# A change to a kernel

A Trainium2 kernel in raw Bass. Each change is traced through the code before it is run; then its result is given, and at the end why.

## The inputs

The reference program's inputs, by name, type and shape:

~~~text
x: float32 [4, 512, 512]
ctx_1024: float32 [4, 512, 256]
g_xattn: float32 [4]
g_ffn: float32 [4]
L0_xattn_in_proj_w: float32 [512, 256]
L0_xattn_conv_w: float32 [512, 1, 4]
L0_xattn_conv_b: float32 [512]
L0_xattn_x_proj_w: float32 [48, 512]
L0_xattn_dt_proj_w: float32 [512, 16]
L0_xattn_dt_proj_b: float32 [512]
L0_xattn_A_log: float32 [512, 16]
L0_xattn_D: float32 [512]
L0_ffn_w_gate: float32 [512, 2048]
L0_ffn_w_up: float32 [512, 2048]
L0_ffn_w_down: float32 [2048, 512]
L1_xattn_Wq: float32 [128, 256]
L1_xattn_bq: float32 [128]
L1_xattn_Wk: float32 [128, 256]
L1_xattn_bk: float32 [128]
L1_ffn_gate_w: float32 [1408, 512]
L1_ffn_up_w: float32 [1408, 512]
L1_ffn_down_w: float32 [512, 1408]
L1_ffn_gate_s: float32 [1408]
L1_ffn_up_s: float32 [1408]
L1_ffn_down_s: float32 [512]
L2_xattn_in_proj_w: float32 [512, 256]
L2_xattn_conv_w: float32 [512, 4]
L2_xattn_conv_b: float32 [512]
L2_xattn_x_proj_w: float32 [48, 512]
L2_xattn_dt_proj_w: float32 [512, 16]
L2_xattn_dt_proj_b: float32 [512]
L2_xattn_A_log: float32 [512, 16]
L2_xattn_D: float32 [512]
L2_ffn_gate_w: float32 [512, 1536]
L2_ffn_up_w: float32 [512, 1536]
L2_ffn_down_w: float32 [1536, 512]
L2_ffn_gate_scale: float32 [1536]
L2_ffn_up_scale: float32 [1536]
L2_ffn_down_scale: float32 [512]
L3_xattn_Wq: float32 [512, 2048]
L3_xattn_Wk: float32 [256, 2048]
L3_xattn_Wv: float32 [256, 2048]
L3_xattn_Wo: float32 [2048, 512]
L3_xattn_gq: float32 [128]
L3_xattn_gk: float32 [128]
L3_ffn_w1: float32 [2048, 512]
L3_ffn_b1: float32 [2048]
L3_ffn_gamma: float32 [2048]
L3_ffn_beta: float32 [2048]
L3_ffn_w2: float32 [512, 2048]
L3_ffn_b2: float32 [512]
~~~

## The kernel

This version passes the check below. Parts that the changes do not touch are left out, as marked.

~~~python
from contextlib import ExitStack
import numpy as np
import concourse.bass as bass
from concourse import mybir
P = 128
B, S, D = 4, 512, 512
CD = 256
NT = S // P
NK = D // P
CK = CD // P
EPS = 1e-5
F32 = mybir.dt.float32
# ... lines 13 to 16 left out
AX = mybir.AxisListType
DI, DS, DC, DR = 512, 16, 4, 16
# ... lines 19 to 28 stand in the diff
            names += [("in", 0, e) for e in range(NE)]
        if n == 3:
# ... lines 31 to 38 left out
            names += [("z", t) for t in range(4)]
        if n == 15 and not last:
# ... lines 41 to 47 stand in the diff
TILES = {s: sum(g) for s, g in GROUPS.items()}
TILE_COLS = 3 * D
EARLY = 8
SLOT = 4 * TILE_COLS
H, HD = 16, 128
HEAD_Q, HEAD_KV = NK * HD, CK * 2 * HD
# ... lines 54 to 78 left out
def flamingo(nc, x_d, ctx_d, small_d, rows_d, min_d, mdt_d, ffn_d, qk_d, head_d, wo_d, bit_d, out_d, stages=STAGES):
    with ExitStack() as stack:
        def sb(name, cols, dt=F32, parts=P):
            return stack.enter_context(nc.sbuf_tensor(name, [parts, cols], dt))
        def sem(name):
            return stack.enter_context(nc.semaphore(name))
# ... lines 85 to 87 left out
        ctx = sb("ctx", CK * S)
        ident = sb("ident", P)
# ... lines 90 to 99 left out
        arena = room[:, 0:arena_cols]
        ring = room[:, arena_cols:]
# ... lines 102 to 105 left out
        ps = stack.enter_context(nc.psum_tensor("ps", [P, 8, 512], F32))
        def split(buf, *pieces):
            at, out = 0, []
            for n in pieces:
                out.append(buf[:, at:at + n])
                at += n
            assert at <= buf.shape[1], (at, buf.shape)
            return out
        def t3(ap, a):
            return ap.rearrange("p (a n) -> p a n", a=a)
        ln3, lnT3, ctx3 = t3(ln[:, :], NT), t3(lnT[:, :], NK), t3(ctx[:, :], CK)
# ... lines 117 to 128 left out
        (m_h0, m_h1, m_delta, m_du, m_dA0, m_dA1, m_hT, m_zT, m_bcs, m_xd, m_cT, m_pad, m_diag, m_kctx, m_kv0, m_kv1) = split(
            arena[:, :], *[NE * S] * 8, NBC * S, S, NT * XP, NE * (S + DC - 1), NE * P, CK * S, 4 * HD, 4 * HD)
        m_kv, kctx3 = (m_kv0, m_kv1), t3(m_kctx, CK)
        m_kvw = [down_rows[:, i * HEAD_KV:(i + 1) * HEAD_KV] for i in range(2)]
        m_u, m_nd, m_e, m_w, m_u2, m_nd2 = split(ring, *[NE * S] * 6)
        m_next = ((m_u, m_nd), (m_u2, m_nd2))
        m_dA, m_h = (m_dA0, m_dA1), (m_h0, m_h1)
        m_bc = [m_bcs[:, i * S:(i + 1) * S] for i in range(NBC)]
        hT3, zT3, cT3 = t3(m_hT, NT), t3(m_zT, NT), t3(m_cT, NT)
# ... lines 138 to 143 stand in the diff
        f_sg, f_hT = (f_sg0, f_sg1), (f_hT0, f_hT1)
        rows_sb = {1: down_rows[:, 0:D], 2: down_rows[:, D:2 * D]}
        SLOT2, PIECE = GROUPS[2][0] * TILE_COLS, TILE_COLS
        (e_w, e_lnT, e_sg0, e_sg1, e_h, e_hT0, e_hT1, e_ds, e_out) = split(
            arena[:, :], TILES[2] * TILE_COLS // 2, 3 * NK * S // 2, S, S, 3 * S, 9 * S // 2, 9 * S // 2, D, D)
# ... lines 149 to 151 left out
        e_raw = [ring[:, i * SLOT2:(i + 1) * SLOT2] for i in range(2)]
# ... lines 153 to 174 left out
        def psb(bank, n=1):
# ... lines 176 to 178 left out
        x_done = sem("x_done")
        out_stored = sem("out_stored")
        ln_ready = sem("ln_ready")
        tr_done, lnT_ready = sem("tr_done"), sem("lnT_ready")
# ... lines 183 to 185 left out
        tile_filled, tile_taken = sem("tile_filled"), sem("tile_taken")
        conv_done, u_ready = sem("conv_done"), sem("u_ready")
        bc_stored = [sem("bc_stored0"), sem("bc_stored1")]
        bc_loaded = [sem(f"bc_loaded{i}") for i in range(NBC)]
        sp_exp, sp_one, sp_corrected, sp_ln = sem("sp_exp"), sem("sp_one"), sem("sp_corrected"), sem("sp_ln")
# ... lines 191 to 196 stand in the diff
        delta_ready, dA_ready, scan_done, nsum_done = (
            sem("delta_ready"), sem("dA_ready"), sem("scan_done"), sem("nsum_done"))
# ... lines 199 to 201 left out
        s_dA_ready, s_dBu_ready, s_scan_done, s_hC_ready, s_y_added = (
            sem("s_dA_ready"), sem("s_dBu_ready"), sem("s_scan_done"), sem("s_hC_ready"), sem("s_y_added"))
        g_loaded, g_z_ready, g_y_ready, g_tr = [sem("g_loaded0"), sem("g_loaded1")], sem("g_z_ready"), sem("g_y_ready"), sem("g_tr")
# ... lines 205 to 209 left out
        gate_done, up_done, sg_ready, h_ready = sem("gate_done"), sem("up_done"), sem("sg_ready"), sem("h_ready")
# ... lines 211 to 213 left out
        a_wloaded, a_qk, a_qk_ready, a_e, a_max = sem("a_wloaded"), sem("a_qk"), sem("a_qk_ready"), sem("a_e"), sem("a_max")
# ... lines 215 to 231 left out
        LNT = {1: 0, 2: 1, 3: 2, 5: 3, 6: 4}
        CTX = {0: 0, 2: 1, 6: 2}
        TILE_BASE = {0: 0, 1: B * TILES[0], 2: B * (TILES[0] + TILES[1])}
# ... lines 235 to 243 left out
        STATES = DS // 2
# ... lines 245 to 252 left out
        def kv_stashed(b, h):
            return kv_stash[bass.ds(b * (H * P) + h * P, P), :]
# ... lines 255 to 259 left out
        def batch_tiles(b, last):
            names = LAST_TILES if last else BATCH_TILES
            base = len(FIRST_TILES)
            def tile(*name):
                i = names[name]
                return b * len(BATCH_TILES) + (base + i), 4 + (base + i) % 4
            return tile
        def first_tiles(*name):
            i = FIRST_TILES[name]
            return i, 4 + i % 4
# ... lines 270 to 294 left out
        def _(sp):
            sp.dma_start(small[:, :], small_d).then_inc(small_loaded, 16)
            sp.dma_start(gates[:, 0:8], rows_d[:, 0:8].partition_broadcast(P)).then_inc(small_loaded, 16)
            sp.dma_start(ctx[:, :], ctx_d[0:P, :]).then_inc(ctx_loaded, 16)
# ... lines 299 to 304 stand in the diff
                sp.dma_start(t3(xres[:, b * NT * D:(b + 1) * NT * D], NT),
                             x_d[b * S:(b + 1) * S, :].rearrange("(t p) d -> p t d", p=P)).then_inc(x_loaded, 16)
            def load_ctx(b, used, value):
                sp.wait_ge(used, value)
                sp.dma_start(ctx[:, :], ctx_d[bass.ds(b * P, P), :]).then_inc(ctx_loaded, 16)
            def mamba(stage):
                def store_bc(m, b, xd):
                    rows = scratch[bass.ds(b * (2 * DS) + m * (B * 2 * DS), 2 * DS), :]
                    sp.wait_ge(tile_taken, xd + 1)
                    sp.dma_start(rows, m_xd[DR:XP, :]).then_inc(bc_stored[m], 16)
                store_bc(0, 0, first_tiles("x", 0)[0])
                sp.wait_ge(bc_stored[0], 16)
                sp.dma_start(m_bc[0], bc_row(0, 0, 0)).then_inc(bc_loaded[0], 16)
                def body(b, last):
                    tile = batch_tiles(b, last)
                    for n in range(DS):
                        if n:
# ... lines 322 to 330 stand in the diff
                            store_bc(1, b, tile("x", 1)[0])
                        if n == 12 and not last:
                            store_bc(0, b + 1, tile("x", 0)[0])
                        if n == 13:
                            places = [stashed(a, b) for a in range(3)]
                            sp.wait_ge(stash_ready, b + 1)
                            for place, buf in zip(places, (m_nd2, m_u2, m_zT)):
                                sp.dma_start(place, buf).then_inc(stash_stored, 16)
                    if not last:
                        row = bc_row(0, b + 1, 0)
                        sp.wait_ge(scan_done, b * DS + (DS - 1))
                        sp.dma_start(m_bc[0], row).then_inc(bc_loaded[0], 16)
                batches(sp, body)
                load_ctx(0, tile_filled, batch_tiles(B - 1, True)("in", 1, NE - 1)[0] + 1)
                sp.wait_ge(stash_stored, B * 48)
            def load_constants():
                sp.wait_ge(x_done, B)
# ... lines 348 to 353 stand in the diff
                        sp.wait_ge(g_y_ready, b - 1)
                        sp.wait_ge(g_tr, (b - 1) * NT)
                    if b == 0:
                        sp.wait_ge(s_y_stored, 2 * B * 16)
                    sp.dma_start(g_y[b % 2], stashed(2, b)).then_inc(g_loaded[b % 2], 16)
                    if b == 1:
# ... lines 360 to 365 stand in the diff
                    for g, n in enumerate(GROUPS[s]):
                        if g >= 2:
                            sp.wait_ge(up_done, b * TILES[s] + (TILE_BASE[s] + sum(GROUPS[s][:g - 1])))
                        elif not isinstance(b, int):
                            sp.wait_ge(up_done, b * TILES[s] + (TILE_BASE[s] - sum(GROUPS[s][g + 3:])))
                        elif s:
                            sp.wait_ge(up_done, TILE_BASE[s] - sum(GROUPS[s - 1][g + 3:]))
# ... lines 373 to 378 left out
                        sp.dma_start(ring_dn[g % 2][:, 0:n * D], ffn_d[s][:, at + n * 2 * D:at + n * TILE_COLS]
                                     ).then_inc(dn_loaded[g % 2], 16)
                        at += n * TILE_COLS
                body(0)
                with sp.Fori(1, B) as b:
                    body(b)
            def ffn8(stage):
# ... lines 386 to 391 stand in the diff
                    sp.dma_start(e_bit, bit_d[:, c * BIT_CHUNK:(c + 1) * BIT_CHUNK]).then_inc(b_abs_loaded, 16)
            def attention1(stage):
                def load_raw(i):
                    sp.dma_start(r_raw[i % 2], ffn_d[2][:, i * PIECE:(i + 1) * PIECE]).then_inc(r_loaded[i % 2], 16)
                sp.wait_ge(x_done, B * stage)
                load_raw(0)
                load_raw(1)
                load_ctx(1, a_qk, 2)
# ... lines 400 to 406 left out
            def attention3(stage):
                def load_queries(h, count):
                    sp.wait_ge(h_qp, count)
                    sp.dma_start(h_w[h % 2], head_d[h * P:(h + 1) * P, 0:HEAD_Q]).then_inc(h_wloaded[h % 2], 16)
                def body(b, last):
                    for h in range(H):
                        sp.wait_ge(h_pv, b * H + max(h - 1, 0))
                        sp.dma_start(h_kv[h % 2], kv_stashed(b, h)).then_inc(h_kv_loaded[h % 2], 16)
# ... lines 415 to 419 left out
                            sp.wait_ge(b_wq_ready, b * H)
                        sp.dma_start(h_bit[h % 2], bit_d[:, bass.ds(b * BIT_CHUNK + h * BIT_PIECE, BIT_PIECE)]
# ... lines 422 to 428 stand in the diff
                batches(sp, body)
# ... lines 430 to 448 left out
        def _(pool):
            nc.gpsimd.memset(ident[:, :], 0.0).then_inc(ident_ready, 1)
            pool.wait_ge(ident_ready, 1)
            nc.gpsimd.affine_select(out=ident[:, :], in_=ident[:, :], compare_op=ALU.not_equal, fill=1.0, base=0,
# ... lines 453 to 455 left out
            nc.gpsimd.tensor_copy(identb_, ident[:, :]).then_inc(ident_ready, 1)
            nc.gpsimd.memset(idle[:, :], 0.0).then_inc(ident_ready, 1)
            pool.wait_ge(ident_ready, 5)
            def wait(sem, value, count):
# ... lines 460 to 476 stand in the diff
                    pool.wait_ge(stash_stored, B * 48)
# ... lines 478 to 480 left out
                WAITS = 4 + 2 * STATES
# ... lines 482 to 488 stand in the diff
                        n = s * STATES + j
                        wait(s_dBu_ready, state(s, b, j), before + (1 + 2 * j))
                        pool.dma_start(s_B, bc_row(1, b, n)).then_inc(s_B_loaded, 16)
                        wait(s_hC_ready, state(s, b, j), before + (2 + 2 * j))
                        pool.dma_start(s_C, bc_row(1, b, DS + n)).then_inc(s_C_loaded, 16)
                    at = before + (1 + 2 * STATES)
                    if not last:
                        wait(s_dA_ready, state(s, b, STATES), at)
                        pool.dma_start(s_delta, stashed(0, b + 1)).then_inc(s_delta_loaded, 16)
                        wait(s_dBu_ready, state(s, b, STATES), at + 1)
                        pool.dma_start(s_du, stashed(1, b + 1)).then_inc(s_du_loaded, 16)
# ... lines 500 to 514 stand in the diff
            act.wait_ge(small_loaded, 32)
            nc.scalar.activation(gates[:, 8:16], gates[:, 0:8], ACT.Tanh).then_inc(gates_ready, 1)
# ... lines 517 to 519 left out
            def take_lnT(stage, b):
                for k in range(NK):
                    act.wait_ge(tr_done, (b + B * LNT[stage]) * NK + (k + 1))
                    last = nc.scalar.activation(lnT3[:, k, :], ps[:, 4 + k, :], ACT.Copy)
                last.then_inc(lnT_ready, 1)
# ... lines 525 to 533 left out
            def mamba(stage):
                alog = t3(const(("alog", 0)), NE)
                delta3, e3 = t3(m_delta, NE), t3(m_e, NE)
                def take_inproj(m, f, tile):
                    if not (isinstance(f, int) and f == 0):
                        act.wait_ge(conv_done, f)
                    for e in range(NE):
                        i, bank = tile("in", m, e)
# ... lines 542 to 549 left out
                def take_xd(f, m, b, tile):
                    i, bank = tile("x", m)
# ... lines 552 to 557 left out
                def take_c(tile):
                    for half in range(2):
                        i, bank = tile("c", half)
# ... lines 561 to 563 left out
                def take_dt(m, half, tile):
                    nd3, dtb = t3(m_next[m][1], NE), const(("dtb", m))
                    for e in (2 * half, 2 * half + 1):
                        i, bank = tile("dt", m, e)
                        act.wait_ge(tile_filled, i + 1)
                        nc.scalar.activation(e3[:, e, :], ps[:, bank, :], ACT.Abs, bias=dtb[:, e:e + 1])
                        nc.scalar.activation(nd3[:, e, :], ps[:, bank, :], ACT.Relu, bias=dtb[:, e:e + 1]
                                             ).then_inc(tile_taken, 1)
                def exp_abs(m, tile):
                    take_dt(m, 1, tile)
                    act.wait_ge(tile_taken, tile("dt", m, NE - 1)[0] + 1)
# ... lines 575 to 578 left out
                def decay(n):
                    for e in range(NE):
# ... lines 581 to 586 stand in the diff
                    for n in range(DS):
                        act.wait_ge(scan_done, b * DS + (n + 1))
                        if n + 2 < DS:
                            decay(n + 2)
                        elif not last:
                            if n + 2 == DS:
                                act.wait_ge(delta_ready, b + 2)
                            decay(n + 2 - DS)
# ... lines 595 to 625 left out
                        if n == 15:
                            act.wait_ge(stash_stored, b * 48 + 48)
                            for t in range(NT):
                                i, bank = tile("z", t)
                                act.wait_ge(tile_filled, i + 1)
                                nc.scalar.activation(zT3[:, t, :], ps[:, bank, :], ACT.Silu).then_inc(tile_taken, 1)
                        for t in range(NT):
                            i, bank = tile("h", n, t)
# ... lines 634 to 665 stand in the diff
                    act.wait_ge(x_done, B * stage)
                take_lnT(stage, 0)
                def body(b, last):
                    for t in range(T):
                        act.wait_ge(gate_done, b * T + (TILE_BASE[s] + t + 1))
                        if t >= 2:
                            act.wait_ge(h_ready, b * T + (TILE_BASE[s] + t - 1))
                        else:
                            act.wait_ge(h_ready, b * T + TILE_BASE[s])
                        scale = const(("gs", s))[:, t:t + 1] if s else 1.0
                        nc.scalar.activation(f_sg[t % 2], ps[:, 4 + 2 * (t % 2), :], ACT.Silu, scale=scale
                                             ).then_inc(sg_ready, 1)
                        for j in range(STATES):
                            if (scan_tile(T, j - 1) + 1 if j else 0) == t:
                                state_decay(s, b, j)
                    if not last:
                        act.wait_ge(up_done, (b + 1) * T + TILE_BASE[s])
                        take_lnT(stage, b + 1)
                batches(act, body)
# ... lines 685 to 691 stand in the diff
                        act.wait_ge(h_ready, b * T + (base + max(t - 1, 0)))
                        nc.scalar.activation(e_sg[t % 2], ps[:, 4 + 2 * (t % 2), :], ACT.Silu,
                                             scale=const(("gs", 2))[:, t:t + 1]).then_inc(sg_ready, 1)
                    if not last:
                        act.wait_ge(e_split, b + 1)
                        take_lnT(stage, b + 1)
                batches(act, body)
            def attention1(stage):
                P3, PT3 = t3(a_P, NT), t3(a_PT, NT)
                neg, total = stat[:, 64:68], stat[:, 68:72]
                def take_front(b):
                    act.wait_ge(a_qk, 2 * b + 1)
# ... lines 704 to 814 left out
        def _(pe):
            pe.wait_ge(ident_ready, 5)
            def transpose_ln(stage, b):
                pe.wait_ge(ln_ready, b + (B * stage + 1))
                for k in range(NK):
                    for t in range(NT):
                        last = nc.tensor.transpose(ps[:, 4 + k, t * P:(t + 1) * P], ln3[:, t, k * P:(k + 1) * P], ident[:, :])
                    last.then_inc(tr_done, 1)
            def product(out, parts, more=None):
                for i, (lhsT, rhs) in enumerate(parts):
                    last = nc.tensor.matmul(out, lhsT, rhs, start=(i == 0), stop=(i == len(parts) - 1))
                return last
            def mamba(stage):
# ... lines 828 to 831 left out
                def inproj(m, ctx_count, tile):
                    pe.wait_ge(ctx_loaded, ctx_count * 16)
                    for e in range(NE):
                        i, bank = tile("in", m, e)
                        free(i)
                        product(ps[:, bank, :], [(win[m][:, c, e * P:(e + 1) * P], ctx3[:, c, :]) for c in range(CK)]
                                ).then_inc(tile_filled, 1)
                def xproj(f, m, tile):
                    w3 = t3(m_next[m][0], NE)
                    i, bank = tile("x", m)
                    free(i)
                    pe.wait_ge(u_ready, f + 1)
                    product(ps[0:XP, bank, :], [(wxp[m][:, e, :], w3[:, e, :]) for e in range(NE)]).then_inc(tile_filled, 1)
                def turn_c(tile):
                    for half in range(2):
                        i, bank = tile("c", half)
                        for j in range(2):
                            t = 2 * half + j
# ... lines 850 to 863 stand in the diff
                            mm = product(ps[:, bank, j * 256:(j + 1) * 256],
                                         [(kctx3[:, c, t * P:(t + 1) * P], w[:, c, :]) for c in range(CK)])
                        mm.then_inc(tile_filled, 1)
                def dt(m, half, tile):
                    pe.wait_ge(tile_taken, tile("x", m)[0] + 1)
                    for e in (2 * half, 2 * half + 1):
                        i, bank = tile("dt", m, e)
                        free(i)
                        product(ps[:, bank, :], [(wdt[m][:, e * P:(e + 1) * P], m_xd[0:DR, :])]).then_inc(tile_filled, 1)
                def body(b, last):
                    tile = batch_tiles(b, last)
                    for n in range(DS):
                        h3 = t3(m_h[n % 2], NE)
                        pe.wait_ge(scan_done, b * DS + (n + 1))
                        for t in range(NT):
                            i, bank = tile("h", n, t)
                            free(i)
# ... lines 881 to 887 stand in the diff
                            pe.wait_ge(tile_taken, tile("h", n, t)[0] + 1)
                            mm = nc.tensor.matmul(ps[:, t, :], ident[:, :], hT3[:, t, :], start=(n == 0), stop=(n == DS - 1))
                        mm.then_inc(nsum_done, 1)
                        if n == 0:
                            for t in range(NT):
                                for e in range(NE):
                                    mm = nc.tensor.matmul(ps[:, t, e * P:(e + 1) * P], u3[:, e, t * P:(t + 1) * P],
                                                          diag3[:, e, :], start=False, stop=False)
                            mm.then_inc(Du_summed, 1)
# ... lines 897 to 908 left out
                        if n == 14:
                            pe.wait_ge(ln_ready, b + (B * stage + 1))
                            for k in range(NT):
                                i, bank = tile("z", k)
                                free(i)
                                for t in range(NT):
                                    mm = nc.tensor.transpose(ps[:, bank, t * P:(t + 1) * P], ln3[:, t, k * P:(k + 1) * P], ident[:, :])
                                mm.then_inc(tile_filled, 1)
                        if n == 15 and not last:
# ... lines 918 to 944 stand in the diff
                    pe.wait_ge(x_done, B * stage)
                transpose_ln(stage, 0)
                def body(b, last):
                    first = [0]
                    for n in GROUPS[s]:
                        first.append(first[-1] + n)
# ... lines 951 to 964 left out
                    def down(g):
# ... lines 966 to 975 left out
                        for t in range(NT):
                            for j in range(n):
                                mm = nc.tensor.matmul(ps[:, t, :], hT[:, j, t * P:(t + 1) * P], w[:, j, :],
# ... lines 979 to 983 left out
                    pe.wait_ge(lnT_ready, b + (B * LNT[stage] + 1))
# ... lines 985 to 988 left out
                    if not last:
                        pe.wait_ge(sg_ready, (b + 1) * T + TILE_BASE[s])
                        pe.wait_ge(h_ready, (b + 1) * T + TILE_BASE[s])
# ... lines 992 to 994 left out
            def ffn8(stage):
# ... lines 996 to 1003 stand in the diff
                        if first and g == 0:
                            pe.wait_ge(e_w_loaded, 16)
                        if first and g >= 2:
                            pe.wait_ge(w_rounded, 3 * (g + 1) - EARLY)
                        for j in range(n):
                            t = g * n + j
                            for u, (signal, left) in enumerate(((gate_done, sg_ready), (up_done, h_ready))):
# ... lines 1011 to 1015 left out
                    def down(g):
# ... lines 1017 to 1021 left out
                        for t in range(NT):
                            for j in range(n):
                                for c in range(3):
                                    mm = nc.tensor.matmul(ps[:, t, :], h_pieces[:, c, j, t * P:(t + 1) * P], w[:, j, :],
# ... lines 1026 to 1203 left out
        def _(dve):
# ... lines 1205 to 1224 left out
            def layernorm(stage, b):
                st, mv, var, rs, tmp = stat[:, 0:24], stat[:, 24:32], stat[:, 32:36], stat[:, 36:40], stat[:, 40:48]
                for t in range(NT):
                    last = v.bn_stats(st[:, 6 * t:6 * t + 6], x_tile(b, t))
                link(last)
                v.memset(stat[:, 159:160], 0.0)
                for t in range(NT):
                    last = v.bn_aggr(mv[:, 2 * t:2 * t + 2], st[:, 6 * t:6 * t + 6])
                link(last)
                link(v.tensor_scalar(var, mv.rearrange("p (t c) -> p t c", c=2)[:, :, 1], EPS, None, ALU.add))
                rsqrt(rs, var, NT, tmp)
                if stage in LNT:
                    dve.wait_ge(tr_done, (b + B * LNT[stage]) * NK)
                elif stage:
                    dve.wait_ge(g_z_ready, b)
                for t in range(NT):
                    last = v.tensor_scalar(ln3[:, t, :], x_tile(b, t), mv[:, 2 * t:2 * t + 1], rs[:, t:t + 1],
                                           ALU.subtract, ALU.mult)
                last.then_inc(ln_ready, 1)
            LN_LINKS = 3 + 11
            def add_x(stage, b, t, product):
                return v.scalar_tensor_tensor(out=x_tile(b, t), in0=product, scalar=tg(stage), in1=x_tile(b, t),
                                              op0=ALU.mult, op1=ALU.add)
# ... lines 1248 to 1271 left out
            def mamba(stage):
# ... lines 1273 to 1354 left out
                for e in range(NE):
                    ins = v.tensor_scalar(t3(m_diag, NE)[:, e, :], ident[:, :], const(("dd", 0))[:, e:e + 1], None, ALU.mult)
# ... lines 1357 to 1365 left out
                n = DS + front + 1 + LN_LINKS
                chain.batches_peeled(n + front + 1, n - 1 + LN_LINKS, body)
            def gate_mamba(stage):
                layernorm(stage, 0)
# ... lines 1370 to 1381 stand in the diff
                link(v.tensor_scalar(f_abs.bitcast(I32), f_raw.bitcast(I32), 0x7FFFFFFF, None, ALU.bitwise_and))
                v.tensor_tensor(c[:, 0:3, :], ab[:, 0:1, :].broadcast_to([P, 3, S]), ab[:, 1:4, :], ALU.is_ge)
                v.tensor_tensor(c[:, 3:5, :], ab[:, 1:2, :].broadcast_to([P, 2, S]), ab[:, 2:4, :], ALU.is_ge)
# ... lines 1385 to 1462 left out
            def ffn8(stage):
# ... lines 1464 to 1480 left out
                def body(b, first, last):
                    for g in range(4):
# ... lines 1483 to 1503 left out
                        if g == 1 and not last:
                            layernorm(stage, b + 1)
                    if not last:
                        cut_lnT(b + 1)
                    for t in range(NT):
                        dve.wait_ge(ffn_done, (b + B * 2) * NT + (t + 1))
                        link(v.tensor_tensor(e_out, ps[:, t, :], e_ds, ALU.mult))
                        ins = v.tensor_tensor(x_tile(b, t), x_tile(b, t), e_out, ALU.add)
                        if t < NT - 1:
# ... lines 1513 to 1519 stand in the diff
                body(0, True, False)
# ... lines 1521 to 1528 left out
                dve.wait_ge(x_done, B * (stage + 1))
# ... lines 1530 to 1761 left out
~~~

## The check

Each version is built for the chip and then run in the instruction-level simulator with its race detector on. The run must end, and the outputs must be finite and agree with the reference within bounds. A version can fail by a data race, a semaphore race, a deadlock, NaN or inf, wrong values, a read of memory that it has not written, or a refusal by the build. The simulator fills memory that was never written with NaN and refuses most reads of bytes that still belong to an earlier tile. The race detector takes semaphore waits and drains, with what follows from them, as order. Queue order serves between TensorE's matmuls and transposes, except in the row-tile case below; on another engine it does not order a compute instruction's write after an earlier compute instruction's read, whatever the distance. It also counts as data races, when nothing orders them, two engines on one PSUM bank and 32-partition quadrant, reads included; two matmuls from different row tiles of one tiling mode into one bank and quadrant; and two Pool instructions in which different Q7 cores both read or both write the same 16 partitions, the cores being counted from each operand's start partition. A wait on an engine's compute instruction covers its earlier compute instructions. Most reads of SBUF or PSUM bytes last written under another tensor's name are refused, padding included.

## Change 1, to the kernel above

~~~diff
--- before.py
+++ after.py
@@ -19,10 +19,16 @@
 XP = DR + 2 * DS
 NE = DI // P
 NBC = 2
+KV_HEADS, KV_LEAD = 12, 6
+def kv_slot(n, last):
+    i = n - (DS - KV_HEADS)
+    return i if 0 <= i < (KV_HEADS - KV_LEAD if last else KV_HEADS) else None
 def mamba_tiles(last):
     names = []
     for n in range(DS):
-        names += [("h", n, t) for t in range(4)] + [("kv", n, half) for half in range(2)]
+        names += [("h", n, t) for t in range(4)]
+        if kv_slot(n, last) is not None:
+            names += [("kv", kv_slot(n, last), half) for half in range(2)]
         if n == 0:
             names += [("in", 1, e) for e in range(NE)]
         if n == 2 and not last:
@@ -41,7 +47,9 @@
             names += [("c", 0), ("c", 1)]
     return {name: i for i, name in enumerate(names)}
 FIRST_TILES = {name: i for i, name in enumerate(
-    [("in", 0, e) for e in range(NE)] + [("x", 0), ("c", 0), ("c", 1)] + [("dt", 0, e) for e in range(NE)])}
+    [("in", 0, e) for e in range(NE)] + [("kv", i, half) for i in range(2) for half in range(2)]
+    + [("x", 0), ("c", 0), ("c", 1)] + [("dt", 0, e) for e in range(NE)]
+    + [("kv", i, half) for i in range(2, KV_LEAD) for half in range(2)])}
 BATCH_TILES, LAST_TILES = mamba_tiles(False), mamba_tiles(True)
 assert len(BATCH_TILES) % 4 == 0
 GROUPS = {0: (4, 4, 4, 4), 1: (3, 3, 3, 2), 2: (3, 3, 3, 3)}
@@ -138,6 +146,10 @@
         pad3 = t3(m_pad, NE)
         (g_y0, g_y1, g_z0, _, g_z1) = split(arena[:, TILES[2] * TILE_COLS // 2:], *[NE * S] * 3, 5 * S, NE * S)
         g_y, g_z = (g_y0, g_y1), (g_z0, g_z1)
+        LATE = H - KV_HEADS
+        (g_kvw, g_ctx1) = split(arena[:, 20480:23600], LATE * HEAD_KV, CK * S)
+        g_kctx = (ctx3, t3(g_ctx1, CK))
+        g_kv = [ring[:, TILE_COLS + i * 8 * HD:TILE_COLS + (i + 1) * 8 * HD] for i in range(3)]
         (f_sg0, f_sg1, f_raw, f_abs, f_cmp, f_sum, f_hT0, f_hT1, s_delta, s_du, s_y, s_dA, s_h, s_B, s_C) = split(
             arena[:, :], S, S, 4 * S, 4 * S, 3 * S, 2 * S, 4 * S, 4 * S, *[NE * S] * 5, S, S)
         f_tmp, f_ds = split(arena[:, 10 * S:15 * S], 4 * D, D)
@@ -191,6 +203,9 @@
         kvw_first, kctx_loaded = sem("kvw_first"), sem("kctx_loaded")
         kvw_loaded = [sem("kvw_loaded0"), sem("kvw_loaded1")]
         kv_stored = [sem("kv_stored0"), sem("kv_stored1")]
+        gk_loaded, gkw_loaded = [sem("gk_loaded0"), sem("gk_loaded1")], sem("gkw_loaded")
+        gk_filled, gk_taken, gk_stored = sem("gk_filled"), sem("gk_taken"), [sem(f"gk_stored{i}") for i in range(3)]
+        GK_STORES = [len(range(i, B * LATE, 3)) for i in range(3)]
         diag_ready = sem("diag_ready")
         zeros_added = sem("zeros_added")
         Du_ready, stash_ready, stash_stored, Du_summed = sem("Du_ready"), sem("stash_ready"), sem("stash_stored"), sem("Du_summed")
@@ -299,6 +314,7 @@
             for m in range(2):
                 sp.dma_start(mws[m][:, 0:MW], min_d[m * P:(m + 1) * P, :]).then_inc(mw_loaded[m], 16)
                 sp.dma_start(wdt[m], mdt_d[m * DR:(m + 1) * DR, :]).then_inc(mw_loaded[m], 16)
+            sp.dma_start(m_kctx, ctx_d[0:P, :]).then_inc(kctx_loaded, 16)
             for h in range(2):
                 sp.dma_start(m_kvw[h], head_d[h * P:(h + 1) * P, HEAD_Q:]).then_inc(kvw_first, 16)
             for b in range(B):
@@ -322,9 +338,9 @@
                             row = bc_row(0, b, n)
                             sp.wait_ge(scan_done, b * DS + (n - 1))
                             sp.dma_start(m_bc[n % NBC], row).then_inc(bc_loaded[n % NBC], 16)
-                        if n == 1:
-                            sp.wait_ge(tile_filled, tile("h", 0, 0)[0])
-                            sp.dma_start(m_kctx, ctx_d[bass.ds(b * P, P), :]).then_inc(kctx_loaded, 16)
+                        if n == 10 and not last:
+                            sp.wait_ge(tile_filled, tile("kv", KV_HEADS - KV_LEAD - 1, 1)[0] + 1)
+                            sp.dma_start(m_kctx, ctx_d[bass.ds(b * P + P, P), :]).then_inc(kctx_loaded, 16)
                         if n == 2 and not last:
                             load_ctx(b + 1, tile_filled, tile("in", 1, NE - 1)[0] + 1)
                         if n == 7:
@@ -348,6 +364,13 @@
                 sp.dma_start(a_w, qk_d).then_inc(a_wloaded, 16)
                 sp.dma_start(down_rows[:, :], rows_d[:, 8:8 + 2 * D].partition_broadcast(P)).then_inc(rows_loaded, 16)
             def gate_mamba(stage):
+                sp.wait_ge(a_qk, 2 * B)
+                sp.dma_start(ctx[:, :], ctx_d[0:P, :]).then_inc(gk_loaded[0], 16)
+                sp.wait_ge(s_y_added, 2 * B * STATES)
+                for i in range(LATE):
+                    h = KV_HEADS + i
+                    sp.dma_start(g_kvw[:, i * HEAD_KV:(i + 1) * HEAD_KV], head_d[h * P:(h + 1) * P, HEAD_Q:]
+                                 ).then_inc(gkw_loaded, 16)
                 sp.wait_ge(x_done, B * stage)
                 for b in range(B):
                     if b >= 2:
@@ -360,6 +383,11 @@
                         for parity in range(2):
                             sp.wait_ge(r_stored[parity], EARLY // 2 * 16)
                         sp.dma_start(e_w_words, w_stash).then_inc(e_w_loaded, 16)
+                    if b == 0:
+                        sp.dma_start(g_ctx1, ctx_d[P:2 * P, :]).then_inc(gk_loaded[1], 16)
+                    if b >= 2:
+                        sp.wait_ge(gk_filled, (b - 1) * LATE * 2)
+                        sp.dma_start((ctx[:, :], g_ctx1)[b % 2], ctx_d[b * P:(b + 1) * P, :]).then_inc(gk_loaded[b % 2], 16)
             def ffn(stage, s):
                 def body(b):
                     at = 0
@@ -386,6 +414,8 @@
                 sp.dma_start(e_raw[0][:, 0:PIECE], ffn_d[2][:, EARLY * PIECE:(EARLY + 1) * PIECE]).then_inc(e_loaded[0], 16)
                 sp.dma_start(e_raw[1], ffn_d[2][:, 3 * SLOT2:4 * SLOT2]).then_inc(e_loaded[1], 16)
                 sp.wait_ge(w_rounded, TILES[2] - EARLY)
+                for i in range(3):
+                    sp.wait_ge(gk_stored[i], GK_STORES[i] * 16)
                 for c in range(B):
                     if c:
                         sp.wait_ge(b_wabs, c)
@@ -422,7 +452,9 @@
                                      ).then_inc(b_wloaded[h % 2], 16)
                 sp.wait_ge(x_done, B * stage)
                 for parity in range(2):
-                    sp.wait_ge(kv_stored[parity], B * H * 16)
+                    sp.wait_ge(kv_stored[parity], B * KV_HEADS * 16)
+                for i in range(3):
+                    sp.wait_ge(gk_stored[i], GK_STORES[i] * 16)
                 for h in range(2):
                     sp.dma_start(h_w[h], head_d[h * P:(h + 1) * P, 0:HEAD_Q]).then_inc(h_wloaded[h], 16)
                 sp.dma_start(wo3, wo_d.rearrange("(h p) n -> p h n", p=P)).then_inc(h_wo_loaded, 16)
@@ -460,17 +492,28 @@
                 pool.wait_ge(sem, value)
                 pool.wait_ge(zeros_added, count)
                 nc.gpsimd.tensor_tensor(idle[:, :], idle[:, :], idle[:, :], ALU.add).then_inc(zeros_added, 1)
-            KV_WAITS = 2 * H
+            KV_FIRST, KV_WAITS = 2 * KV_LEAD, 2 * KV_HEADS
+            KV_ALL = KV_WAITS * B
+            def store_unit(place, index, count, next_head, i):
+                for half in range(2):
+                    wait(tile_taken, index[half] + 1, count + half)
+                    pool.dma_start(place[:, half * 4 * HD:(half + 1) * 4 * HD], m_kv[half]).then_inc(kv_stored[half], 16)
+                if next_head is not None:
+                    pool.dma_start(m_kvw[i % 2], head_d[next_head * P:(next_head + 1) * P, HEAD_Q:]
+                                   ).then_inc(kvw_loaded[i % 2], 16)
             def store_kv(b, last):
                 tile = batch_tiles(b, last)
-                for h in range(H):
-                    for half in range(2):
-                        wait(tile_taken, tile("kv", h, half)[0] + 1, b * KV_WAITS + (2 * h + half))
-                        pool.dma_start(kv_stashed(b, h)[:, half * 4 * HD:(half + 1) * 4 * HD], m_kv[half]
-                                       ).then_inc(kv_stored[half], 16)
-                    if h + 2 < H or not last:
-                        h2 = (h + 2) % H
-                        pool.dma_start(m_kvw[h % 2], head_d[h2 * P:(h2 + 1) * P, HEAD_Q:]).then_inc(kvw_loaded[h % 2], 16)
+                slots = KV_HEADS - KV_LEAD if last else KV_HEADS
+                for i in range(slots):
+                    h = (KV_LEAD + i) % KV_HEADS
+                    place = kv_stashed(b + (1 if i >= KV_HEADS - KV_LEAD else 0), h)
+                    store_unit(place, [tile("kv", i, half)[0] for half in range(2)],
+                               b * KV_WAITS + (KV_FIRST + 2 * i),
+                               None if last and i + 2 >= slots else (h + 2) % KV_HEADS, i)
+            def store_late(k):
+                b, h = k // LATE, KV_HEADS + k % LATE
+                wait(gk_taken, 2 * k + 2, KV_ALL + 2 * (B * (4 + 2 * STATES) - 2) + k)
+                pool.dma_start(kv_stashed(b, h), g_kv[k % 3]).then_inc(gk_stored[k % 3], 16)
             def feed_states(stage, s):
                 pool.wait_ge(x_done, B * stage)
                 if s == 0:
@@ -482,7 +525,7 @@
                 pool.dma_start(s_delta, stashed(0, 0)).then_inc(s_delta_loaded, 16)
                 pool.dma_start(s_du, stashed(1, 0)).then_inc(s_du_loaded, 16)
                 def body(b, last):
-                    before = b * WAITS + (s * (B * WAITS - 2) + B * KV_WAITS)
+                    before = b * WAITS + (s * (B * WAITS - 2) + KV_ALL)
                     wait(s_y_stored, b * 16 + s * B * 16, before)
                     pool.dma_start(s_y, stashed(2, b)).then_inc(s_y_loaded, 16)
                     for j in range(STATES):
@@ -500,15 +543,23 @@
                     wait(s_y_added, state(s, b, STATES), at + (0 if last else 2))
                     pool.dma_start(stashed(2, b), s_y).then_inc(s_y_stored, 16)
                 batches(pool, body)
+            for i in range(KV_LEAD):
+                store_unit(kv_stashed(0, i), [first_tiles("kv", i, half)[0] for half in range(2)], 2 * i,
+                           (i + 2) % KV_HEADS, i)
             batches(pool, store_kv)
             for half in range(2):
-                pool.wait_ge(kv_stored[half], B * H * 16)
+                pool.wait_ge(kv_stored[half], B * KV_HEADS * 16)
             if stages > 1:
                 feed_states(1, 0)
             if stages > 3:
                 feed_states(3, 1)
+                for k in range(B * LATE):
+                    store_late(k)
             if stages > 1:
                 pool.wait_ge(s_y_stored, B * 16 * (2 if stages > 3 else 1))
+            if stages > 3:
+                for i in range(3):
+                    pool.wait_ge(gk_stored[i], GK_STORES[i] * 16)
         @block.scalar
         def _(act):
             chain = Chain(act, act_chain)
@@ -581,6 +632,12 @@
                         last_a = nc.scalar.activation(t3(m_dA[n % 2], NE)[:, e, 1:], delta3[:, e, 1:], ACT.Exp,
                                                       scale=alog[:, e, n:n + 1])
                     last_a.then_inc(dA_ready, 1)
+                def take_kv(slot, stored, tile):
+                    for half in range(2):
+                        i, bank = tile("kv", slot, half)
+                        act.wait_ge(kv_stored[half], stored)
+                        act.wait_ge(tile_filled, i + 1)
+                        nc.scalar.activation(m_kv[half], ps[:, bank, :], ACT.Copy).then_inc(tile_taken, 1)
                 def body(b, last):
                     front_b, front_a = 2 * b + 1, 2 * b + 2
                     tile = batch_tiles(b, last)
@@ -634,32 +691,55 @@
                             act.wait_ge(tile_filled, i + 1)
                             nc.scalar.activation(hT3[:, t, :], ps[:, bank, :], ACT.Copy,
                                                  scale=cT3[:, t, DR + DS + n:DR + DS + n + 1]).then_inc(tile_taken, 1)
-                        for half in range(2):
-                            i, bank = tile("kv", n, half)
-                            act.wait_ge(kv_stored[half], b * (H * 16) + n * 16)
-                            act.wait_ge(tile_filled, i + 1)
-                            nc.scalar.activation(m_kv[half], ps[:, bank, :], ACT.Copy).then_inc(tile_taken, 1)
+                        slot = kv_slot(n, last)
+                        if slot is not None:
+                            take_kv(slot, b * (KV_HEADS * 16) + (KV_LEAD + slot) * 16, tile)
                     if not last:
                         take_c(tile)
                         act.wait_ge(tile_taken, tile("c", 1)[0] + 1)
                 take_inproj(0, 0, first_tiles)
+                take_kv(0, 0, first_tiles)
                 silu_u(0, 0)
+                take_kv(1, 16, first_tiles)
                 take_xd(0, 0, 0, first_tiles)
                 take_c(first_tiles)
                 take_dt(0, 0, first_tiles)
                 exp_abs(0, first_tiles)
+                take_kv(2, 32, first_tiles)
                 ln_w(0)
                 act.wait_ge(tile_taken, first_tiles("c", 1)[0] + 1)
+                take_kv(3, 48, first_tiles)
+                take_kv(4, 64, first_tiles)
                 act.wait_ge(delta_ready, 1)
                 decay(0)
                 decay(1)
+                take_kv(5, 80, first_tiles)
                 batches(act, body)
             def gate_mamba(stage):
-                for b in range(B):
+                def gate(b):
                     if b >= 2:
                         act.wait_ge(g_y_ready, b - 1)
                     act.wait_ge(ln_ready, B * stage + b + 1)
                     nc.scalar.activation(g_z[b % 2], ln[:, :], ACT.Silu).then_inc(g_z_ready, 1)
+                def units(first, last):
+                    for k in range(first, last):
+                        if k >= 3:
+                            act.wait_ge(gk_stored[k % 3], k // 3 * 16)
+                        for half in range(2):
+                            act.wait_ge(gk_filled, 2 * k + half + 1)
+                            nc.scalar.activation(g_kv[k % 3][:, half * 4 * HD:(half + 1) * 4 * HD],
+                                                 ps[:, 4 + 2 * (k % 2) + half, :], ACT.Copy).then_inc(gk_taken, 1)
+                units(0, 1)
+                gate(0)
+                units(1, 2)
+                gate(1)
+                units(2, 5)
+                gate(2)
+                units(5, 9)
+                gate(3)
+                units(9, 13)
+                take_lnT(stage + 1, 0)
+                units(13, B * LATE)
             def ffn(stage, s):
                 T = TILES[s]
                 if s:
@@ -685,7 +765,6 @@
             def ffn8(stage):
                 T, base = TILES[2], TILE_BASE[2]
                 act.wait_ge(x_done, B * stage)
-                take_lnT(stage, 0)
                 def body(b, last):
                     for t in range(T):
                         act.wait_ge(gate_done, b * T + (base + t + 1))
@@ -850,14 +929,15 @@
                             mm = nc.tensor.transpose(ps[:, bank, j * XP:(j + 1) * XP], m_xd[0:XP, t * P:(t + 1) * P],
                                                      ident[0:XP, 0:XP])
                         mm.then_inc(tile_filled, 1)
-                def keys_values(b, h, tile):
-                    w = t3(m_kvw[h % 2], CK)
-                    if h == 0:
-                        pe.wait_ge(kctx_loaded, b * 16 + 16)
+                def keys_values(slot, ctx_count, weights, tile):
+                    w = t3(m_kvw[slot % 2], CK)
+                    pe.wait_ge(kctx_loaded, ctx_count * 16)
+                    if isinstance(weights, int) and weights == 0:
                         pe.wait_ge(kvw_first, 32)
-                    pe.wait_ge(kvw_loaded[h % 2], b * (H // 2 * 16) + h // 2 * 16)
+                    else:
+                        pe.wait_ge(kvw_loaded[slot % 2], weights * 16)
                     for half in range(2):
-                        i, bank = tile("kv", h, half)
+                        i, bank = tile("kv", slot, half)
                         free(i)
                         for j in range(2):
                             t = 2 * half + j
@@ -881,7 +961,10 @@
                             for e in range(NE):
                                 mm = nc.tensor.transpose(ps[:, bank, e * P:(e + 1) * P], h3[:, e, t * P:(t + 1) * P], ident[:, :])
                             mm.then_inc(tile_filled, 1)
-                        keys_values(b, n, tile)
+                        slot = kv_slot(n, last)
+                        if slot is not None:
+                            keys_values(slot, b + (2 if slot >= KV_HEADS - KV_LEAD else 1),
+                                        b * (KV_HEADS // 2) + (KV_LEAD + slot) // 2, tile)
                         if n == 0:
                             pe.wait_ge(y_ready, b)
                         for t in range(NT):
@@ -918,27 +1001,57 @@
                             turn_c(tile)
                 pe.wait_ge(mw_loaded[0], 32)
                 inproj(0, 1, first_tiles)
+                for i in range(2):
+                    keys_values(i, 1, i // 2, first_tiles)
                 xproj(0, 0, first_tiles)
                 pe.wait_ge(tile_taken, first_tiles("c", 1)[0] - 3)
                 pe.wait_ge(tile_taken, first_tiles("x", 0)[0] + 1)
                 turn_c(first_tiles)
                 dt(0, 0, first_tiles)
                 dt(0, 1, first_tiles)
+                for i in range(2, KV_LEAD):
+                    keys_values(i, 1, i // 2, first_tiles)
                 pe.wait_ge(diag_ready, 1)
                 batches(pe, body)
-                pe.wait_ge(tile_taken, batch_tiles(B - 1, True)("kv", DS - 1, 1)[0] + 1)
+                pe.wait_ge(tile_taken, batch_tiles(B - 1, True)("h", DS - 1, NT - 1)[0] + 1)
             def gate_mamba(stage):
-                for b in range(B):
+                w4 = g_kvw.rearrange("p (i c n) -> p i c n", i=LATE, c=CK)
+                def units(first, last):
+                    for k in range(first, last):
+                        b, i = divmod(k, LATE)
+                        if i == 0:
+                            pe.wait_ge(gk_loaded[b % 2], b // 2 * 16 + 16)
+                        if k >= 2:
+                            pe.wait_ge(gk_taken, 2 * k - 2)
+                        for half in range(2):
+                            for j in range(2):
+                                t = 2 * half + j
+                                mm = product(ps[:, 4 + 2 * (k % 2) + half, j * 256:(j + 1) * 256],
+                                             [(g_kctx[b % 2][:, c, t * P:(t + 1) * P], w4[:, i, c, :]) for c in range(CK)])
+                            mm.then_inc(gk_filled, 1)
+                def gate(b):
                     y3 = t3(g_y[b % 2], NE)
                     pe.wait_ge(g_y_ready, b + 1)
-                    if b < 2:
-                        pe.wait_ge(x_done, B * stage)
-                    else:
-                        pe.wait_ge(x_done, B * stage + b - 1)
+                    pe.wait_ge(x_done, B * stage + b)
                     for t in range(NT):
                         for e in range(NE):
-                            mm = nc.tensor.transpose(ps[:, 4 * (b % 2) + t, e * P:(e + 1) * P], y3[:, e, t * P:(t + 1) * P], ident[:, :])
+                            mm = nc.tensor.transpose(ps[:, t, e * P:(e + 1) * P], y3[:, e, t * P:(t + 1) * P], ident[:, :])
                         mm.then_inc(g_tr, 1)
+                pe.wait_ge(sg_ready, TILE_BASE[2])
+                pe.wait_ge(h_ready, TILE_BASE[2])
+                pe.wait_ge(gkw_loaded, LATE * 16)
+                units(0, 3)
+                gate(0)
+                units(3, 6)
+                gate(1)
+                units(6, 10)
+                gate(2)
+                units(10, 13)
+                pe.wait_ge(gk_taken, 26)
+                transpose_ln(stage + 1, 0)
+                gate(3)
+                pe.wait_ge(lnT_ready, B * LNT[stage + 1] + 1)
+                units(13, B * LATE)
             def ffn(stage, s):
                 T = TILES[s]
                 if s:
@@ -996,8 +1109,7 @@
                 T, base, n = TILES[2], TILE_BASE[2], GROUPS[2][0]
                 w5 = e_w.rearrange("p (g c) -> p g c", g=4)
                 x_pieces = e_lnT.rearrange("p (c k s) -> p c k s", c=3, k=NK)
-                pe.wait_ge(x_done, B * stage)
-                transpose_ln(stage, 0)
+                pe.wait_ge(gk_taken, 2 * B * LATE)
                 def body(b, first, last):
                     def gate_up(g):
                         w = w5[:, g, 0:n * 2 * D].rearrange("p (u k j i) -> p u k j i", u=2, k=NK, i=P)
@@ -1370,12 +1482,15 @@
                 for b in range(B):
                     if b < B - 1:
                         layernorm(stage, b + 1)
+                    else:
+                        dve.wait_ge(g_z_ready, B)
+                        layernorm(stage + 1, 0)
                     dve.wait_ge(g_loaded[b % 2], (b // 2 + 1) * 16)
                     dve.wait_ge(g_z_ready, b + 1)
                     v.tensor_tensor(g_y[b % 2], g_y[b % 2], g_z[b % 2], ALU.mult).then_inc(g_y_ready, 1)
                     for t in range(NT):
                         dve.wait_ge(g_tr, b * NT + t + 1)
-                        ins = add_x(stage, b, t, ps[:, 4 * (b % 2) + t, :])
+                        ins = add_x(stage, b, t, ps[:, t, :])
                     ins.then_inc(x_done, 1)
             def top2(raw, out):
                 ab, c, sm = t3(f_abs, 4), f_cmp.bitcast(BF16).rearrange("p (c n) -> p c n", n=S), f_sum.bitcast(BF16).rearrange("p (c n) -> p c n", n=S)
@@ -1513,7 +1628,6 @@
                             link(ins)
                     ins.then_inc(x_done, 1)
                 dve.wait_ge(x_done, B * stage)
-                layernorm(stage, 0)
                 dve.wait_ge(rows_loaded, 16)
                 v.tensor_scalar(e_ds, rows_sb[2], tg(stage), None, ALU.mult)
                 cut_lnT(0)
~~~

### Trace

1. Hunks in order.
- Names: `kv_slot`, 12 kv slots per batch at n=4..15 (last batch 6, n=4..9); `FIRST_TILES` gains 12 kv tiles.
- Views: `g_kvw`, `g_ctx1` in arena from 20480; `g_kv` in `ring`; `g_kctx`.
- Sems: `gk_loaded`, `gkw_loaded`, `gk_filled`, `gk_taken`, `gk_stored`.
- SP: `m_kctx` loaded at start and at n=10; gate loads of ctx and weights; `gk_stored` waits before `e_bit` and in attention3.
- Pool: `store_unit`, `store_late`, new `zeros_added` counts.
- ACT: `take_kv`; gate and units interleaved; `take_lnT(stage + 1, 0)` moved there.
- PE: `keys_values` arguments; gate transposes in banks 0-3, units in 4-7; `transpose_ln` moved.
- DVE: `layernorm(stage + 1, 0)` moved into gate b=3; `add_x` reads banks 0-3.

2. Tile numbers. FIRST: in 0-3, kv0 4,5, kv1 6,7, x 8, c 9,10, dt 11-14, kv2..kv5 15-22. The base goes from 11 to 23, both 3 mod 4. A full batch loses 8 tiles, so the modulo-4 assert holds. PE issues in, kv0, kv1, x, c, dt, kv2-5. ACT takes in, kv0, kv1, x, c, dt (second half inside `exp_abs`), kv2, kv3, kv4, kv5. The sequences agree. `tile_taken >= 10-3=7` before `turn_c` frees the banks of tiles 5 and 6. `free` is left out, but it takes the same index.

3. Does the front deadlock? `xproj` needs `u_ready`, which follows ACT's `take_kv(0)` and `silu_u`; PE fills kv0 before `xproj`. `take_kv(1)` needs `kv_stored >= 16`, issued by Pool after tiles 4 and 5 are taken. No cycle. kv2's tile 15 follows dt tiles that ACT has taken.

4. Units u=12b+6+slot. The weights for u are load u//2 on parity u%2: the code gives `b*6 + (6+slot)//2`. Unit 2 waits 16 on parity 0, loaded by `store_unit` i=0 after both halves are taken, so PE's reads have ended. Slot 0 of b=0 is head 6, loaded by i=4. Slot 6 is head 0 of batch b+1; `kctx_loaded` count is b+2. Last batch: slots 0..5, with loads dropped for i=4,5. Total 6+36+6=48=4*12, as `kv_stored` expects.

5. Could the n=10 `m_kctx` load overwrite data in use? It waits for kv slot 5 filled, PE's n=9. Slot 6 at n=10 waits for the new load. SP has already loaded bc 10, and scan 9 uses bc 9, so SP's wait resolves.

6. Pool counts: lead 0..11, body `b*24+12+2i`, total 96=`KV_ALL`. Each feed stage adds B*WAITS-2; late counts start at `KV_ALL + 2*(B*WAITS-2)`. They match.

7. End of mamba: the last batch has no kv at n=15; h(15,3) is its final take. Is `m_kv` still being read when state buffers overwrite it? Pool waits both `kv_stored` totals 768 before feeding the states.

8. Arena. The f split puts `s_h` at 19968-22016, `s_B` at 22016-22528, `s_C` at 22528-23040. `g_kvw` is 20480-22528, `g_ctx1` 22528-23552 (3072 of 3120 columns). SP waits `s_y_added >= 2*B*STATES`, after the last state arithmetic, before writing. The e split ends at 9216+3072+1024+1536+4608+1024=20480, so ffn8 does not touch the weights. Lines 149-151 are left out; `e_bit` waits for all `gk_stored` in any case.

9. Ring. `g_kv` spans 1536-4608. Early ffn8 loads cover `e_raw[0]` 0-1536 and `e_raw[1]` 4608-9216: disjoint. Did PE finish the old ring weights? ACT writes after `gk_filled`, from PE instructions behind ffn 3; the Trainium skill (TensorE) says matmuls complete in program order. Reuse waits `gk_stored[k%3] >= k//3*16`; totals 6,5,5 fit.

10. PSUM. Units start after `sg_ready` and `h_ready` reach 4*27=108, so banks 4-7 are released. Unit k waits `gk_taken >= 2k-2`, which is units 0..k-2. The second `start` in a bank follows a closed group, so the clearing of bits per bank described under PSUM in the Trainium skill loses nothing. Gate b waits `x_done >= 16+b` before banks 0-3 are rewritten. `transpose_ln` waits `gk_taken 26`; units 13+ wait `lnT_ready 13`.

11. Context: ctx reload at b=2 waits `gk_filled 8` (units 0-3); `g_ctx1` at b=3 waits 16 (units 4-7). Unit 8 waits `gk_loaded[0]` 32 and unit 12 `gk_loaded[1]` 32.

12. Gate deadlock run. PE units 0-2 need ACT unit 0 only. ACT gate 0, DVE `g_y_ready 1`, PE gate 0. ACT unit 1, gate 1, then units 2-4; PE units 3-5 need units 0-3 taken. PE gate 1 needs DVE b=1, with `g_z_ready 2` present. SP b=2 needs `g_tr 4` and filled 8: present. PE units 6-9 need units to 7 taken; ACT gate 2 needs `g_y_ready 1` and `ln_ready 19`, then takes 5-8. PE gate 2 needs `g_y_ready 3`, reached with ACT gate 2. SP b=3 needs `g_tr 8`, `gk_filled 16`: both before unit 12. ACT gate 3 needs `ln_ready 20`, from DVE b=2. PE reaches `gk_taken 26`, DVE gives `ln_ready 21` before `g_y_ready 4`, and PE transposes before gate 3. It completes.

13. Moved layernorm. Is x_tile(0) ordered? DVE waited `g_tr` of b=1, and PE waited `x_done 17` before it. Is `ln`, `mv` or `rs` overwritten too early? `g_z_ready 4` follows ACT's `ln_ready 20` wait, covering DVE's last reads and ACT's own. `tr_done 48` covers PE's earlier transposes.

14. PE in ffn8 loses its opening `x_done` wait. Are banks 0-3 written while `add_x` of b=3 reads? DVE still waits `x_done 20` before `cut_lnT(0)`, whose pieces PE must await before `gate_up`; the wait itself lies in left-out lines. ACT keeps its `x_done` wait, and the lnT copy is taken exactly once.

15. DRAM: heads 0-11 come from mamba, 12-15 from the late units; attention3 waits for both totals. The riskiest access is `g_kvw` over `s_h` and `s_B`, closed by `sp.wait_ge(s_y_added, 2 * B * STATES)`. No fault follows from the printed lines; the forecast is a pass, with residual risk in hidden aliases.

Verdict before the run: it passes the check (chance of passing: 79 in 100).

### Result

The version passed the check. It also gave the right result on a Trainium2 chip.

## Why change 1 passed

A near version failed with a semaphore race:

~~~text
SemaphoreRace: Activation (I-3901) waits for semaphore $132 kv_stored0 >= 784, which can be met by Pool (I-2087) (incremented it to 784) and also by Pool (I-2103) (incremented it to 816): on hardware the wait may pass after either.
~~~

From that version to this one (the hunks that bear on the fault; 4 others are left out):

~~~diff
--- before.py
+++ after.py
@@ -206,5 +205,6 @@
         kv_stored = [sem("kv_stored0"), sem("kv_stored1")]
         gk_loaded, gkw_loaded = [sem("gk_loaded0"), sem("gk_loaded1")], sem("gkw_loaded")
-        gk_filled, gk_taken = sem("gk_filled"), sem("gk_taken")
+        gk_filled, gk_taken, gk_stored = sem("gk_filled"), sem("gk_taken"), [sem(f"gk_stored{i}") for i in range(3)]
+        GK_STORES = [len(range(i, B * LATE, 3)) for i in range(3)]
         diag_ready = sem("diag_ready")
         zeros_added = sem("zeros_added")
@@ -511,8 +513,6 @@
             def store_late(k):
                 b, h = k // LATE, KV_HEADS + k % LATE
-                for half in range(2):
-                    wait(gk_taken, 2 * k + half + 1, KV_ALL + 2 * (B * (4 + 2 * STATES) - 2) + 2 * k + half)
-                    pool.dma_start(kv_stashed(b, h)[:, half * 4 * HD:(half + 1) * 4 * HD], g_kv[k % 3][half]
-                                   ).then_inc(kv_stored[half], 16)
+                wait(gk_taken, 2 * k + 2, KV_ALL + 2 * (B * (4 + 2 * STATES) - 2) + k)
+                pool.dma_start(kv_stashed(b, h), g_kv[k % 3]).then_inc(gk_stored[k % 3], 16)
             def feed_states(stage, s):
                 pool.wait_ge(x_done, B * stage)
@@ -723,10 +724,10 @@
                 def units(first, last):
                     for k in range(first, last):
+                        if k >= 3:
+                            act.wait_ge(gk_stored[k % 3], k // 3 * 16)
                         for half in range(2):
-                            if k >= 3:
-                                act.wait_ge(kv_stored[half], (B * KV_HEADS + k - 2) * 16)
                             act.wait_ge(gk_filled, 2 * k + half + 1)
-                            nc.scalar.activation(g_kv[k % 3][half], ps[:, 4 + 2 * (k % 2) + half, :], ACT.Copy
-                                                 ).then_inc(gk_taken, 1)
+                            nc.scalar.activation(g_kv[k % 3][:, half * 4 * HD:(half + 1) * 4 * HD],
+                                                 ps[:, 4 + 2 * (k % 2) + half, :], ACT.Copy).then_inc(gk_taken, 1)
                 units(0, 1)
                 gate(0)
~~~

The likeliest break was reuse of the three late buffers `g_kv`. ACT takes units 0, 1 and 2 and must then know that unit 0's store has read its buffer. By then Pool may have issued all three stores.

In the near version each half's stores shared one semaphore, on top of mamba's 4·12·16 = 768. For k = 3 the wait `(B * KV_HEADS + k - 2) * 16` is 784. Stores 0, 1 and 2 bring the semaphore to 784, 800 and 816. The message names the wait for 784 and Pool's increments to 784 and 816 as both able to meet it. The Trainium skill's page "DMA: Bandwidth & Descriptors" gives the same rule: a DMA's engines finish independently, so two in flight on one semaphore can fill each other's count. It asks for one semaphore per in-flight slot.

This version has that. `store_late` increments `gk_stored[k % 3]`, and ACT waits `act.wait_ge(gk_stored[k % 3], k // 3 * 16)` before unit k. Store k needs `gk_taken` 2k+2, so it is issued only after unit k is written, hence after store k-3 landed. Each semaphore has one store in flight. The last wait, k = 15, is 80 on semaphore 0, and the totals are 6, 5 and 5 stores. Mamba's `kv_stored` is safe likewise: one buffer per half, and a wait before each rewrite.

The trace in hindsight. The forecast was right. Steps 4, 6, 8, 10, 11 and 12 recount correctly, down to the 48 mamba units, the Pool count 96, `s_h` ending at 22016 and `gk_taken` 26. Step 9 came nearest to the deciding place: it quoted `gk_stored[k%3] >= k//3*16` and the totals 6, 5, 5, but treated it as buffer reuse. It never asked how many stores can be in flight on one semaphore, nor did step 4 for `kv_stored`. Step 15 named the `g_kvw` overlap as the riskiest access instead. Steps 2 and 14 leaned on left-out lines (`free`, and PE's wait on the cut pieces); the passing run settles both for the checker.

To carry over. When a change rotates DMA stores through several buffers, count how many stores can be in flight on each completion semaphore when a partial count is awaited. More than one lets a later store's increments meet the wait, so each buffer needs its own semaphore, unless the later store's increments are ordered after the wait or after the increments that it counts.
